# A change to a kernel

A Trainium2 kernel in Tile. Each change is traced through the code before it is run; then its result is given, and at the end why.

## The inputs

From the reference program:

~~~python
kernel_name = 'mk_flamingo_gated_d2_seqx_r8_4d34d0'
~~~

The reference program's inputs, by name, type and shape:

~~~text
x: float32 [32, 128, 128]
ctx_1024: float32 [32, 77, 128]
mask_BxS2_bf1: bool [32, 77]
g_xattn: float32 [2]
g_ffn: float32 [2]
L0_xattn_W_q: float32 [16, 128, 8]
L0_xattn_W_k: float32 [16, 128, 8]
L0_xattn_W_v: float32 [16, 128, 8]
L0_xattn_W_o: float32 [128, 128]
L0_xattn_b_o: float32 [128]
L0_ffn_w1: float32 [512, 128]
L0_ffn_conv_w: float32 [512, 1, 3]
L0_ffn_conv_b: float32 [512]
L0_ffn_w2: float32 [128, 512]
L1_xattn_g_x: float32 [128]
L1_xattn_b_x: float32 [128]
L1_xattn_g_l: float32 [128]
L1_xattn_b_l: float32 [128]
L1_xattn_Wq: float32 [128, 1024]
L1_xattn_Wkv: float32 [128, 2048]
L1_xattn_Wout: float32 [1024, 128]
L1_xattn_g_o: float32 [128]
L1_xattn_b_o: float32 [128]
L1_ffn_Wg: float32 [8, 128]
L1_ffn_W1: float32 [8, 256, 128]
L1_ffn_W2: float32 [8, 256, 128]
L1_ffn_W3: float32 [8, 128, 256]
~~~

## The kernel

This version passes the check below. Parts that the changes do not touch are left out, as marked.

~~~python
from contextlib import ExitStack
import concourse.bass as bass
import concourse.tile as tile
from concourse import bass_utils, mybir
from concourse._compat import with_exitstack
dt = mybir.dt
F32 = dt.float32
F16 = dt.float16
BF = dt.bfloat16
U8 = dt.uint8
U32 = dt.uint32
I32 = dt.int32
DRAM = bass.MemoryType.DRAM
AF = mybir.ActivationFunctionType
ALU = mybir.AluOpType
AX = mybir.AxisListType
PSUM = bass.MemoryType.PSUM
S = 128
D = 128
T = 77
H = 16
EPS = 1e-5
MAGIC = 12582912.0
BUFS = {}
BANKS = {}
PSTAG = {}
P = dict(la=0.0, wa=16.0, lb=6.0, wb=12.0, lead=0.5, pr0=1.0, pr1=8.0, prk=0.5, d1=18.0, d1w=5.0, d2=8.0)
GB = 4
N_A, N_B = 55, 21
NCH = 10
SW = 16.0
SB = 16.0
SG = 256.0
SV = 64.0
SO = 64.0
SM = 4.0
SM3 = 16.0
C_ID = 0
C_SEL = 128
C_MSK = 130
C_IOT = 160
C_JOT = 168
C_N = 232
K_NEG = 0
K_TRI = 512
K_N = 640
def const_arrays():
# ... lines 48 to 62 left out
    for j in range(4):
        k[j, K_NEG + 128 * j:K_NEG + 128 * j + 128] = -1.0
    k[:, K_TRI:K_TRI + 128] = p[:, None] < p[None, :]
    return c, k
def chunk_heads(i):
    h0 = (128 * i) // T
    h1 = min(128 * i + 127, H * T - 1) // T
    return h0, h1 - h0 + 1
class Kern:
    def __init__(self, tc, ctx, io):
        self.tc, self.nc, self.ctx, self.io = tc, tc.nc, ctx, io
        self.B = io["x"].shape[0]
        ng = self.B // GB
        cuts = {8: [0, 3, 6, 7, 8], 2: [0, 1, 2], 1: [0, 1]}.get(ng) or list(range(ng + 1))
        self.rg = list(zip(cuts[:-1], cuts[1:]))
        self.cp = ctx.enter_context(tc.tile_pool(name="const", bufs=1))
        self.wp = None
        self.dp = ctx.enter_context(tc.tile_pool(name="dram", bufs=1, space=DRAM))
        self.pp = ctx.enter_context(tc.tile_pool(name="psum", space=PSUM))
        self.n = 0
    def const(self, shape, dtype, name):
        return self.cp.tile(shape, dtype, tag=name, name=name)
    def work(self, shape, dtype, tag, bufs=2):
        self.n += 1
        bufs = BUFS.get(tag)
        return self.wp.tile(shape, dtype, tag=tag, name=f"{tag}_{self.n}", **({} if bufs is None else dict(bufs=bufs)))
    def bank(self, tag, dtype=F32, cols=512):
        self.n += 1
        bufs = BANKS.get(tag)
        return self.pp.tile([128, cols], dtype, tag=tag, name=f"{tag}_{self.n}", **({} if bufs is None else dict(bufs=bufs)))
    def pt(self):
        return self.bank("psT")
    def pm(self):
        return self.bank("psM")
    def ps(self, dtype=F32, cols=512):
        return self.bank(PSTAG.get(self.cur, "psF"), dtype, cols)
    def pss(self):
        return self.bank("psS")
    def split(self, hi, lo, src, scale=None):
        nc = self.nc
        if scale is None:
            nc.scalar.copy(hi, src)
            nc.vector.tensor_tensor(lo, src, hi, ALU.subtract)
        else:
            nc.scalar.activation(hi, src, AF.Copy, scale=scale)
            nc.vector.scalar_tensor_tensor(lo, src, scale, hi, ALU.mult, ALU.subtract)
    def mm3(self, out, lh, ll, rh, rl):
        nc = self.nc
        nc.tensor.matmul(out, lhsT=lh, rhs=rh, start=True, stop=False)
        nc.tensor.matmul(out, lhsT=lh, rhs=rl, start=False, stop=False)
        nc.tensor.matmul(out, lhsT=ll, rhs=rh, start=False, stop=True)
    def prep(self):
# ... lines 115 to 141 left out
        self.gx, self.bx, self.gl, self.bl = (cols[:, i:i + 1] for i in range(4))
        rows = self.const([128, 3, 128], F32, "vrows")
        for i, nm in enumerate(("L0_xattn_b_o", "L1_xattn_g_o", "L1_xattn_b_o")):
            nc.sync.dma_start(rows[:, i, :], io[nm].unsqueeze(0).to_broadcast([128, 128]))
        nc.vector.tensor_scalar(rows[:, 0, :], rows[:, 0, :], tgA, None, ALU.mult)
        nc.vector.tensor_scalar(rows[:, 1:3, :], rows[:, 1:3, :], tgC, None, ALU.mult)
        self.boA, self.goC, self.boC = (rows[:, i, :] for i in range(3))
        m8 = self.work([self.B, T], U8, "mask8", 1)
        nc.sync.dma_start(m8, io["mask"])
        mf = self.work([self.B, T], F32, "maskf", 1)
        nc.vector.tensor_scalar(mf, m8, 0.0, None, ALU.not_equal)
        p = self.ps()
        nc.tensor.transpose(p[:T, :self.B], mf, self.ident[:self.B, :self.B])
# ... lines 155 to 157 left out
    def prep_a(self, tgA):
# ... lines 159 to 179 left out
        self.woA = self.const([128, 128], F32, "woA")
        nc.vector.tensor_scalar(self.woA, p[:, :128], tgA, 1.0 / SW, ALU.mult, ALU.mult)
        self.vA = []
        for i in range(2):
            vh = self.const([128, NCH, 3, 9], F16, f"vAh{i}")
            vl = self.const([128, NCH, 3, 9], F16, f"vAl{i}")
            nc.vector.memset(vl, 0.0)
            nc.vector.tensor_copy(
                vh[:, :, :, 8], self.cst[:, C_MSK:C_MSK + 30].rearrange("p (c h) -> p c h", h=3))
            self.vA.append((vh, vl))
        self.sA = []
        for i in range(1):
            t = self.const([128, NCH * 128], F32, f"sA{i}")
            nc.vector.memset(t[:, H * T:], 0.0)
            self.sA.append(t)
    def ternary(self, w, n, name):
        nc = self.nc
        a = self.work([128, 1], F32, "tern_s")
        nc.vector.tensor_reduce(a, w, AX.XY, ALU.add, apply_absolute_value=True)
        ones = self.work([128, 128], F32, "tern_ones", 1)
        nc.vector.memset(ones, 1.0)
        p = self.ps()
        nc.tensor.matmul(p[:, 0:1], lhsT=ones, rhs=a, start=True, stop=True)
        mean = self.const([128, 1], F32, name + "_mean")
        nc.vector.tensor_scalar(mean, p[:, 0:1], 1.0 / 65536.0, 1e-5, ALU.mult, ALU.max)
        sc = self.const([128, 1], F32, name + "_sc")
        nc.vector.reciprocal(sc, mean)
        inv = self.const([128, 1], F32, name + "_inv")
        nc.vector.reciprocal(inv, sc)
        r = self.work([128, n, 128], F32, "tern_r")
        nc.vector.tensor_scalar(r, w, sc, MAGIC, ALU.mult, ALU.add)
        nc.vector.tensor_scalar(r, r, MAGIC, -1.0, ALU.subtract, ALU.max)
        q = self.work([128, n, 128], BF, "tern_q")
        nc.vector.tensor_scalar(q, r, 1.0, None, ALU.min)
        return q, inv
    def prep_b(self, tgB):
        nc, io = self.nc, self.io
        w = self.work([128, 4, 128], F32, "wprep4")
        nc.sync.dma_start(w, io["L0_ffn_w1"].rearrange("(c f) d -> f c d", c=4))
        q, self.inv1 = self.ternary(w, 4, "t1")
        p = self.ps(BF)
        for c in range(4):
            nc.tensor.transpose(p[:, 128 * c:128 * c + 128], q[:, c, :], self.identb)
        self.w1B = self.const([128, 4, 128], F16, "w1B")
        nc.vector.tensor_copy(self.w1B.rearrange("p c f -> p (c f)"), p)
        w = self.work([128, 4, 128], F32, "wprep4")
        nc.sync.dma_start(w, io["L0_ffn_w2"].rearrange("d (c f) -> d c f", c=4))
        q, inv2 = self.ternary(w, 4, "t2")
        p = self.ps(BF)
        for c in range(4):
            nc.tensor.transpose(p[:, 128 * c:128 * c + 128], q[:, c, :], self.identb)
        self.w2B = self.const([128, 4, 128], BF, "w2B")
        nc.vector.tensor_copy(self.w2B.rearrange("p c f -> p (c f)"), p)
        self.k2 = self.const([128, 1], F32, "k2")
        nc.vector.tensor_scalar(self.k2, inv2, tgB, 1.0 / 127.0, ALU.mult, ALU.mult)
        self.k1 = self.const([128, 1], F32, "k1")
        nc.vector.tensor_scalar(self.k1, self.inv1, 1.0 / 127.0, None, ALU.mult)
        cw = self.const([128, 4, 4], F32, "convw")
        nc.sync.dma_start(cw[:, :, 0:3], io["L0_ffn_conv_w"].rearrange("(c f) o k -> f c (o k)", c=4))
        nc.sync.dma_start(cw[:, :, 3], io["L0_ffn_conv_b"].rearrange("(c f) -> f c", c=4),
                          allow_slow_non_contiguous=True)
        nc.vector.tensor_scalar(cw[:, :, 0:3], cw[:, :, 0:3], 1.0 / SB, None, ALU.mult)
        self.cw = cw
    def prep_c(self):
        nc, io = self.nc, self.io
        self.G = [self.const([128, H, 128], F16, f"G{i}") for i in range(2)]
        self.wvC = [self.const([128, 1024], F16, f"wvC{i}") for i in range(2)]
        self.woC = [self.const([128, 8, 128], F16, f"woC{i}") for i in range(2)]
        wT = []
        for nm, sl in (("Wq", slice(0, 1024)), ("Wkv", slice(0, 1024))):
            w = self.work([128, 8, 128], F32, "wprep8")
            nc.sync.dma_start(w, io["L1_xattn_" + nm][:, sl].rearrange("d (c e) -> d c e", c=8))
            t = self.work([128, 8, 128], F32, "wT8")
            for h in range(2):
                p = self.ps()
                for c in range(4):
                    nc.tensor.transpose(p[:, 128 * c:128 * c + 128], w[:, 4 * h + c, :], self.ident)
                nc.vector.tensor_copy(t[:, 4 * h:4 * h + 4, :].rearrange("p c d -> p (c d)"), p)
            wT.append(t)
            yield
        for q in range(4):
            p = (self.ps(), self.ps())
            for j in range(4):
                h = 4 * q + j
                r = 64 * (h % 2)
                nc.tensor.matmul(p[h % 2][:, 128 * (j // 2):128 * (j // 2) + 128],
                                 lhsT=wT[0][r:r + 64, h // 2, :], rhs=wT[1][r:r + 64, h // 2, :],
                                 start=True, stop=True)
            dsts = [g[:, 4 * q:4 * q + 4, :].rearrange("p (a r) d -> p r a d", r=2) for g in self.G]
            for r in range(2):
                src = p[r][:, 0:256].rearrange("p (a d) -> p a d", a=2)
                nc.scalar.activation(dsts[0][:, r], src, AF.Copy, scale=SG)
                nc.vector.scalar_tensor_tensor(dsts[1][:, r], src, SG, dsts[0][:, r], ALU.mult, ALU.subtract)
            yield
        w = self.work([128, 1024], F32, "wprep8")
        nc.sync.dma_start(w, io["L1_xattn_Wkv"][:, 1024:2048])
        self.split(self.wvC[0], self.wvC[1], w, SV)
        w = self.work([128, 8, 128], F32, "wprep8")
        nc.sync.dma_start(w, io["L1_xattn_Wout"].rearrange("(c e) d -> e c d", c=8))
        self.split(self.woC[0], self.woC[1], w, SO)
        yield
        self.vC = []
        for i in range(4):
            vh = self.const([128, 2, 8, 66], F16, f"vCh{i}")
            vl = self.const([128, 2, 8, 66], F16, f"vCl{i}")
            nc.vector.memset(vh[:, 0, :, 64:65], 1.0)
            self.vC.append((vh, vl))
    def prep_d(self):
        nc, io = self.nc, self.io
        E = 8
        self.WD = self.dp.tile([E, 128, 1536], F16, tag="WD", name="WD")
        for e in range(E):
            w = self.work([128, 6, 128], F32, "wmoe")
            nc.sync.dma_start(w[:, 0:2, :], io["L1_ffn_W1"][e].rearrange("(c h) d -> h c d", c=2))
            nc.sync.dma_start(w[:, 2:4, :], io["L1_ffn_W2"][e].rearrange("(c h) d -> h c d", c=2))
            nc.sync.dma_start(w[:, 4:6, :], io["L1_ffn_W3"][e].rearrange("d (c h) -> d c h", c=2))
            o = self.work([128, 1536], F16, "wmoeo")
            p = self.ps()
            for c in range(4):
                nc.tensor.transpose(p[:, 128 * c:128 * c + 128], w[:, c, :], self.ident)
            self.split(o[:, 0:512], o[:, 512:1024], p, SM)
            p = self.ps()
            for c in range(2):
                nc.tensor.transpose(p[:, 128 * c:128 * c + 128], w[:, 4 + c, :], self.ident)
            self.split(o[:, 1024:1280], o[:, 1280:1536], p[:, 0:256], SM3)
            nc.sync.dma_start(self.WD[e], o)
            yield
        w = self.work([8, 128], F32, "wgprep")
        nc.sync.dma_start(w, io["L1_ffn_Wg"])
        p = self.ps()
        nc.tensor.transpose(p[:, 0:8], w, self.ident[0:8, 0:8])
        self.Wg = [self.const([128, 8], F16, f"Wg{i}") for i in range(2)]
        self.split(self.Wg[0], self.Wg[1], p[:, 0:8], SW)
        zero = self.work([128, 1024], F32, "zero", 1)
        nc.vector.memset(zero, 0.0)
        self.xs, self.ys = [], []
        for i, (g0, g1) in enumerate(self.rg):
            n = self.nblk(i)
            x = self.dp.tile([n * 128, D], F32, tag=f"xs{i}", name=f"xs{i}")
            y = self.dp.tile([n * 128, D], F32, tag=f"ys{i}", name=f"ys{i}")
            v = x.rearrange("(p r) d -> p (r d)", p=128)
            for o in range(0, n * D, 1024):
                nc.sync.dma_start(v[:, o:o + 1024], zero)
            self.xs.append(x)
            self.ys.append(y)
        self.x4 = [self.dp.tile([128, GB, D], F32, tag=f"x4_{g}", name=f"x4_{g}") for g in range(self.B // GB)]
    def nblk(self, i):
        g0, g1 = self.rg[i]
        n = 2 * (g1 - g0) * GB * S // 128 + 7
        return n + n % 2
    def ln_stats(self, src, rows=128, tag="f"):
        nc = self.nc
        mv = self.work([128, GB, 2], F32, "ln_mv" + tag, 2)
        for b in range(GB):
            st = self.work([128, 6], F32, "ln_st" + tag, 4)
            nc.vector.bn_stats(st[:rows], src[:, b, :])
            nc.vector.bn_aggr(mv[:rows, b, :], st[:rows])
        return mv[:rows, :, 0], mv[:rows, :, 1]
    def rsqrt(self, var, rows=128, mul=1.0, add=EPS, tag="f"):
        nc = self.nc
        n = var.shape[1]
        t = self.work([128, GB], F32, "rs_t" + tag, 2)
        nc.vector.tensor_scalar(t[:rows, :n], var, mul, add, ALU.mult, ALU.add)
        r = self.work([128, GB], F32, "rs_r" + tag, 2)
        nc.gpsimd.tensor_tensor(r[:rows, :n], t[:rows, :n], self.mhalf[:rows, :n], ALU.pow)
        return r[:rows, :n]
    def ln_apply(self, dst, src, m, r):
        for b in range(GB):
            self.nc.vector.tensor_scalar(dst[:, b, :], src[:, b, :], m[:, b:b + 1], r[:, b:b + 1],
                                         ALU.subtract, ALU.mult)
    def transpose4(self, src, rows=128):
        p = self.ps()
        for b in range(GB):
            self.nc.tensor.transpose(p[:, rows * b:rows * b + rows], src[:, b, :], self.ident[:rows, :rows])
        return p[:, 0:GB * rows]
    def load(self, g):
        nc = self.nc
        x = self.work([128, GB, D], F32, "x", 3)
        nc.sync.dma_start(x, self.io["x"][GB * g:GB * g + GB].rearrange("b s d -> s b d"))
        c = self.work([T, GB, D], F32, "ctx", 2)
        nc.sync.dma_start(c, self.io["ctx"][GB * g:GB * g + GB].rearrange("b t d -> t b d"))
        mk = self.work([128, GB, T], U8, "mask", 2)
        nc.sync.dma_start(
            mk.rearrange("p b t -> p (b t)"),
            self.io["mask"][GB * g:GB * g + GB].rearrange("b t -> (b t)").unsqueeze(0).to_broadcast([128, GB * T]))
        return dict(g=g, x=x, ctx=c, mask=mk)
    def gen_a(self, st):
        nc = self.nc
        x, c, g = st["x"], st["ctx"], st["g"]
        m, v = self.ln_stats(x)
        r = self.rsqrt(v)
        z = self.work([128, GB, D], F32, "fz", 5)
        self.ln_apply(z, x, m, r)
        yield
        p = self.transpose4(z)
        zh = self.work([128, 512], F16, "zh", 1)
        zl = self.work([128, 512], F16, "zl", 1)
        self.split(zh, zl, p)
        nc.gpsimd.tensor_tensor(x, x, self.boA.unsqueeze(1).to_broadcast([128, GB, D]), ALU.add)
        yield
        p = self.transpose4(c, T).rearrange("p (b t) -> p b t", t=T)
        ce = [self.work([128, GB, 204], F16, f"ce{i}", 1) for i in range(2)]
        self.split(ce[0][:, :, 0:T], ce[1][:, :, 0:T], p)
        for t in ce:
            nc.vector.tensor_copy(t[:, :, T:2 * T], t[:, :, 0:T])
            nc.vector.tensor_copy(t[:, :, 2 * T:204], t[:, :, 0:50])
        yield
        qA = self.work([128, 4, 512], F16, "qA", 1)
        kA = self.work([128, 4, GB, T], F16, "kA", 1)
        for cc in range(4):
            pq = self.ps()
            self.mm3(pq, self.wqA[0][:, cc].rearrange("p a r k -> p (a r k)"),
                     self.wqA[1][:, cc].rearrange("p a r k -> p (a r k)"), zh, zl)
            t = self.work([128, 512], F16, "qkh", 1)
            nc.scalar.copy(t, pq)
            nc.vector.scalar_tensor_tensor(qA[:, cc, :], t, self.cst[:, C_SEL:C_SEL + 1], pq, ALU.mult, ALU.add)
            yield
            pk = self.ps()
            pkv = pk[:, 0:GB * T].rearrange("p (b t) -> p b t", t=T)
            self.mm3(pkv, self.wkA[0][:, cc].rearrange("p a r k -> p (a r k)"),
                     self.wkA[1][:, cc].rearrange("p a r k -> p (a r k)"),
                     ce[0][:, :, 0:T], ce[1][:, :, 0:T])
            t = self.work([128, 512], F16, "qkh", 1)
            nc.scalar.copy(t[:, 0:GB * T], pk[:, 0:GB * T])
            nc.vector.scalar_tensor_tensor(kA[:, cc].rearrange("p b t -> p (b t)"), t[:, 0:GB * T],
                                           self.cst[:, C_SEL + 1:C_SEL + 2], pk[:, 0:GB * T], ALU.mult, ALU.add)
            yield
        prev = None
        for b in range(GB):
            yield from self.attn_a1(st, b, qA, kA, ce)
            if prev is not None:
                yield from self.attn_a3(st, *prev)
            PL = yield from self.attn_a2(b)
            prev = (b, *PL)
        yield from self.attn_a3(st, *prev)
    def attn_a1(self, st, b, qA, kA, ce):
        nc = self.nc
        sA = self.sA[0]
        vh, vl = self.vA[b % 2]
        mx = self.work([128, 4, 4], F32, "mxA")
        sv = sA[:, 0:H * T].rearrange("p (c r t) -> p r c t", r=4, t=T)
        for r in range(4):
            ps = self.ps()
            for cc in range(4):
                nc.tensor.matmul(ps[:, T * cc:T * cc + T],
                                 lhsT=qA[32 * r:32 * r + 32, cc, S * b:S * b + S],
                                 rhs=kA[32 * r:32 * r + 32, cc, b, :], start=True, stop=True)
            pv4 = ps[:, 0:4 * T].rearrange("p (c t) -> p c t", t=T)
            nc.vector.tensor_reduce(mx[:, r, :], pv4, AX.X, ALU.max)
            nc.vector.tensor_tensor(sv[:, r], pv4, mx[:, r, :].unsqueeze(2).to_broadcast([128, 4, T]), ALU.subtract)
            if r % 2:
                yield
        pv = self.ps()
        for i in range(NCH):
            h0, nh = chunk_heads(i)
            o = (128 * i) % T
            w = 24 if nh == 3 else 16
            self.mm3(pv[:, 24 * i:24 * i + w], ce[0][:, b, o:o + 128], ce[1][:, b, o:o + 128],
                     self.wvA[0][:, 8 * h0:8 * h0 + w], self.wvA[1][:, 8 * h0:8 * h0 + w])
            if i == 4:
                yield
        vm = self.work([128, NCH, 3, 8], F32, "vmA", 1)
        msk = self.cst[:, C_MSK:C_MSK + 30]
        for i0, i1, nh in self.vruns():
            nc.vector.tensor_tensor(
                vm[:, i0:i1, 0:nh, :],
                pv[:, 24 * i0:24 * i1].rearrange("p (c h k) -> p c h k", h=3, k=8)[:, :, 0:nh, :],
                msk.rearrange("p (c h) -> p c h", h=3)[:, i0:i1, 0:nh].unsqueeze(3).to_broadcast(
                    [128, i1 - i0, nh, 8]), ALU.mult)
            nc.scalar.copy(vh[:, i0:i1, 0:nh, 0:8], vm[:, i0:i1, 0:nh, :])
            nc.gpsimd.tensor_tensor(vl[:, i0:i1, 0:nh, 0:8], vm[:, i0:i1, 0:nh, :], vh[:, i0:i1, 0:nh, 0:8],
                                    ALU.subtract)
        yield
    def attn_a2(self, b):
        nc = self.nc
        sA = self.sA[0]
        P = self.work([128, NCH, 128], F32, "PA", 1)
        L = self.work([128, NCH, 128], F16, "PAl", 1)
# ... lines 458 to 501 left out
    def vruns(self):
        runs = []
        for i in range(NCH):
            nh = chunk_heads(i)[1]
            nh = min(nh, 3)
            if runs and runs[-1][2] == nh:
                runs[-1][1] = i + 1
            else:
                runs.append([i, i + 1, nh])
        return runs
    def lo_of(self, lo, p32, eng=None):
        (eng or self.nc.gpsimd).tensor_tensor(lo, p32, p32.bitcast(BF)[:, 1::2], ALU.subtract)
    def gen_b(self, st):
        nc = self.nc
# ... lines 516 to 523 left out
        am = self.work([128, GB], F32, "amaxc")
        nc.vector.tensor_scalar(am, amax, 1e-5, None, ALU.max)
        sc = self.work([128, GB], F32, "qsc")
        nc.vector.reciprocal(sc, am)
        nc.vector.tensor_scalar(sc, sc, 127.0, None, ALU.mult)
        u = self.work([128, GB, D], F32, "fz", 5)
        for b in range(GB):
            nc.vector.tensor_scalar(u[:, b, :], z[:, b, :], sc[:, b:b + 1], MAGIC, ALU.mult, ALU.add)
        isc = self.work([128, GB], F32, "qisc")
        nc.vector.tensor_scalar(isc, am, self.k1, SB, ALU.mult, ALU.mult)
# ... lines 534 to 559 left out
        for b in range(GB):
# ... lines 561 to 564 left out
            yield
        nc.vector.tensor_scalar(am2, am2, 2e-5, None, ALU.max)
        sc2 = self.work([128, GB], F32, "qsc")
        nc.vector.reciprocal(sc2, am2)
        nc.vector.tensor_scalar(sc2, sc2, 127.0, None, ALU.mult)
        isc2 = self.work([128, GB], F32, "qisc")
        nc.vector.tensor_scalar(isc2, am2, self.k2, 0.5, ALU.mult, ALU.mult)
# ... lines 572 to 592 left out
    def gen_cprep(self, st):
# ... lines 594 to 609 left out
        nc.scalar.copy(kv[0][:, :, 0:S], lt)
        nc.gpsimd.tensor_tensor(kv[1][:, :, 0:S], lt, kv[0][:, :, 0:S], ALU.subtract)
        yield
        p = self.transpose4(zc, T)
        ct = self.work([128, GB, T], F32, "fz", 5)
        nc.vector.tensor_scalar(ct.rearrange("p b t -> p (b t)"), p, self.gx, self.bx, ALU.mult, ALU.add)
        im = self.work([128, GB, T], U8, "imask", 1)
        nc.vector.tensor_scalar(im, st["mask"], 0.0, None, ALU.is_equal)
        nc.vector.copy_predicated(ct, im, lt[:, :, 0:1].to_broadcast([128, GB, T]))
        nc.scalar.copy(kv[0][:, :, S:S + T], ct)
        nc.gpsimd.tensor_tensor(kv[1][:, :, S:S + T], ct, kv[0][:, :, S:S + T], ALU.subtract)
        yield
    def unit(self, k):
        pair, r = divmod(k, 8)
        hq, j = divmod(r, 2)
        b = 2 * pair + j
        return dict(k=k, pair=pair, hq=hq, b=b, st=self.sts[b // GB], bl=b % GB)
# ... lines 627 to 641 left out
    def c_v(self, pair, hf, j, s):
# ... lines 643 to 655 left out
        else:
            mcol = self.maskT[:, b:b + 1]
            nc.scalar.activation(hi, src, AF.Copy, scale=mcol)
            nc.vector.scalar_tensor_tensor(lo, src, mcol, hi, ALU.mult, ALU.subtract)
            nc.gpsimd.tensor_copy(vh[:T, 1, :, 64], mcol.to_broadcast([T, 8]))
    def c_max(self, k, hf):
        nc = self.nc
        u = self.unit(k)
        K = S + T
# ... lines 665 to 680 left out
    def c_exp(self, k, s):
# ... lines 682 to 697 left out
        P = self.work([128, 512], F32, f"PC{s}", 2)
        nc.scalar.activation(P[:n], pt[:n], AF.Exp, scale=1.0 / (8.0 * SG))
        L = self.work([128, 512], F16, f"PCl{s}", 2)
        self.lo_of(L[:n], P[:n])
        us["P"].append(P)
        us["L"].append(L)
    def c_pv1(self, k):
        nc = self.nc
# ... lines 706 to 719 left out
    def c_pv2(self, k):
# ... lines 721 to 732 left out
        O = self.O[u["b"]]
# ... lines 734 to 739 left out
    def c_out1(self, b, hf):
        nc = self.nc
        O = self.O[b]
        if hf == 0:
            self.oT[b] = (self.work([128, 1024], F32, "oTC", 2), self.work([128, 1024], F16, "oTCl", 2))
        oT, oL = self.oT[b]
        pt = self.pm()
        for c in range(4):
            nc.tensor.transpose(pt[:, 128 * c:128 * c + 128], O[:, 128 * c:128 * c + 128], self.ident)
        nc.scalar.copy(oT[:, 512 * hf:512 * hf + 512], pt)
        self.lo_of(oL[:, 512 * hf:512 * hf + 512], oT[:, 512 * hf:512 * hf + 512])
    def c_out2(self, b):
        nc = self.nc
        oT, oL = self.oT.pop(b)
        st = self.sts[b // GB]
        po = self.pm()
        out = po[:, 0:128]
        for c in range(8):
            oh = oT[:, 128 * c:128 * c + 128].bitcast(BF)[:, 1::2]
            nc.tensor.matmul(out, lhsT=oh, rhs=self.woC[0][:, c, :], start=(c == 0), stop=False)
            nc.tensor.matmul(out, lhsT=oh, rhs=self.woC[1][:, c, :], start=False, stop=False)
        for c in range(8):
            nc.tensor.matmul(out, lhsT=oL[:, 128 * c:128 * c + 128], rhs=self.woC[0][:, c, :], start=False,
                             stop=(c == 7))
        st6 = self.work([128, 6], F32, "ln_stc", 2)
        nc.vector.bn_stats(st6, out)
        mv = self.work([128, 2], F32, "mvO")
        nc.vector.bn_aggr(mv, st6)
        k = 1.0 / (SV * SO)
        r = self.rsqrt(mv[:, 1:2], mul=k * k, tag="c")
        rk = self.work([128, 1], F32, "rk")
        nc.vector.tensor_scalar(rk, r, k, None, ALU.mult)
        z = self.work([128, D], F32, "zo", 1)
        nc.vector.tensor_scalar(z, out, mv[:, 0:1], rk, ALU.subtract, ALU.mult)
        x = st["x"][:, b % GB, :]
        nc.gpsimd.tensor_tensor(z, z, self.goC, ALU.mult)
        nc.gpsimd.tensor_tensor(x, x, self.boC, ALU.add)
        nc.gpsimd.tensor_tensor(x, x, z, ALU.add)
    def gen_d1(self, g):
        nc = self.nc
        st = self.sts[g]
        i = next(i for i, (a, b) in enumerate(self.rg) if a <= g < b)
        g0, g1 = self.rg[i]
        if g == g0:
            nb = (g1 - g0) * GB
            r = self.rt[i] = dict(
                oh=self.work([128, nb, 2, 8], F32, f"roh{nb}", 2), pf=self.work([128, nb, 8], F32, f"rpf{nb}", 2),
                pr=self.work([128, nb, 2], F32, f"rpr{nb}", 2), z=[])
            r["cnt"] = self.work([128, 8], F32, "rcnt", 3)
            nc.vector.memset(r["cnt"], 0.0)
        r = self.rt[i]
        bs = slice((g - g0) * GB, (g - g0) * GB + GB)
        x = st["x"]
        nc.sync.dma_start(self.x4[g], x)
        m, v = self.ln_stats(x, tag="d")
        rs = self.rsqrt(v, tag="d")
        z = self.work([128, GB, D], F32, "dz", 4)
        self.ln_apply(z, x, m, rs)
        r["z"].append(z)
        yield
        p = self.transpose4(z)
        zh = self.work([128, 512], F16, "dzh", 1)
        zl = self.work([128, 512], F16, "dzl", 1)
        self.split(zh, zl, p)
        yield
        pg = self.ps()
        for b in range(GB):
            sl = slice(S * b, S * b + S)
            self.mm3(pg[:, 8 * b:8 * b + 8], zh[:, sl], zl[:, sl], self.Wg[0], self.Wg[1])
        gate = self.work([128, GB, 8], F32, "gate")
        nc.vector.tensor_copy(gate.rearrange("p b e -> p (b e)"), pg[:, 0:8 * GB])
        yield
        mx = self.work([128, GB, 8], F32, "gmx")
        ix = self.work([128, GB, 8], U32, "gix")
        for b in range(GB):
            nc.vector.max(mx[:, b, :], gate[:, b, :])
            nc.vector.max_index(ix[:, b, :], mx[:, b, :], gate[:, b, :])
        ixf = self.work([128, GB, 2], F32, "gixf")
        nc.vector.tensor_copy(ixf, ix[:, :, 0:2])
        yield
        pr = r["pr"][:, bs, :]
        dlt = self.work([128, GB], F32, "gdl")
        nc.vector.tensor_tensor(dlt, mx[:, :, 1], mx[:, :, 0], ALU.subtract)
        ex = self.work([128, GB], F32, "gex")
        nc.scalar.activation(ex, dlt, AF.Exp, scale=1.0 / SW)
        nc.vector.tensor_scalar(dlt, ex, 1.0, None, ALU.add)
        nc.vector.reciprocal(pr[:, :, 0], dlt)
        nc.vector.tensor_tensor(pr[:, :, 1], pr[:, :, 0], ex, ALU.mult)
        nc.vector.tensor_scalar(pr, pr, self.tgD, 1.0 / (2.0 * SM * SM * SM3), ALU.mult, ALU.mult)
        oh = r["oh"][:, bs]
        for k in range(2):
            nc.vector.tensor_tensor(oh[:, :, k, :], self.cst[:, C_IOT:C_IOT + 8].unsqueeze(1).to_broadcast([128, GB, 8]),
                                    ixf[:, :, k:k + 1].to_broadcast([128, GB, 8]), ALU.is_equal)
        M = self.work([128, GB, 8], BF, "gM")
        nc.vector.tensor_tensor(M, oh[:, :, 0, :], oh[:, :, 1, :], ALU.add)
        yield
        pf = self.ps()
        for b in range(GB):
            for bb in range(b + 1):
                nc.tensor.matmul(pf[:, 8 * b:8 * b + 8], lhsT=self.tri if bb == b else self.ones, rhs=M[:, bb, :],
                                 start=(bb == 0), stop=(bb == b))
        for b in range(GB):
            nc.tensor.matmul(pf[:, 8 * GB:8 * GB + 8], lhsT=self.ones, rhs=M[:, b, :], start=(b == 0), stop=(b == GB - 1))
        nc.vector.tensor_tensor(r["pf"][:, bs, :], pf[:, 0:8 * GB].rearrange("p (b e) -> p b e", e=8),
                                r["cnt"].unsqueeze(1).to_broadcast([128, GB, 8]), ALU.add)
        cnt = self.work([128, 8], F32, "rcnt", 3)
        nc.vector.tensor_tensor(cnt, pf[:, 8 * GB:8 * GB + 8], r["cnt"], ALU.add)
        r["cnt"] = cnt
        yield
    def gen_d2(self, i):
        nc = self.nc
        r = self.rt.pop(i)
        g0, g1 = self.rg[i]
        nb, n = (g1 - g0) * GB, self.nblk(i)
        ti = self.work([128, 8], I32, "rti")
        nc.vector.tensor_scalar(ti, r["cnt"], 127.0, None, ALU.add)
        nc.vector.tensor_scalar(ti, ti, 7, None, ALU.arith_shift_right)
        nbf = self.work([128, 8], F32, "rnb")
        nc.vector.tensor_copy(nbf, ti)
        inc = self.work([128, 8], F32, "rinc")
        nc.vector.tensor_tensor_scan(inc, self.ones[:, 0:8], nbf, 0.0, ALU.mult, ALU.add)
        base = self.work([128, 8], F32, "rbase")
        nc.vector.tensor_tensor(base, inc, nbf, ALU.subtract)
        nc.vector.tensor_scalar(base, base, 128.0, None, ALU.mult)
        cmp = self.work([1, 40, 8], F32, "rcmp", 1)
        nc.vector.tensor_tensor(cmp[:, 0:n, :], self.cst[0:1, C_JOT:C_JOT + n].unsqueeze(2).to_broadcast([1, n, 8]),
                                inc[0:1].unsqueeze(1).to_broadcast([1, n, 8]), ALU.is_ge)
        ej = self.work([1, 64], F32, "rej", 1)
        nc.vector.tensor_reduce(ej[:, 0:n], cmp[:, 0:n, :], AX.X, ALU.add)
        eji = self.work([1, 64], I32, "reji", 2)
        nc.vector.tensor_scalar(eji[:, 0:n], ej[:, 0:n], 7.0, None, ALU.min)
        t = self.work([128, nb, 8], F32, "rt", 1)
        nc.vector.tensor_tensor(t, r["pf"], base.unsqueeze(1).to_broadcast([128, nb, 8]), ALU.add)
        sl = self.work([128, nb, 2], F32, "rsl", 1)
        for k in range(2):
            u = self.work([128, nb, 8], F32, "ru", 2)
            nc.vector.tensor_tensor(u, r["oh"][:, :, k, :], t, ALU.mult)
            nc.vector.tensor_reduce(sl[:, :, k], u, AX.X, ALU.add)
        si = self.work([128, nb, 2], I32, "rsi", 2)
        nc.vector.tensor_copy(si, sl)
        yield
        xs, ys = self.xs[i], self.ys[i]
        for b in range(nb):
            for k in range(2):
                nc.gpsimd.indirect_dma_start(
                    xs, bass.IndirectOffsetOnAxis(ap=si[:, b, k:k + 1].bitcast(U32), axis=0),
                    r["z"][b // GB][:, b % GB, :], None)
            yield
        np_ = n // 2
        B = {}
        for q in range(np_ + 2):
            if 0 <= q - 2 < np_:
                self.block_3(i, q - 2, B)
                yield
            if q < np_:
                self.block_1(i, q, eji, B)
                yield
            if 0 <= q - 1 < np_:
                yield from self.block_2(q - 1, B)
        pr = r["pr"]
        for g in range(g0, g1):
            x = self.work([128, GB, D], F32, "xr", 1)
            nc.sync.dma_start(x, self.x4[g])
            for b in range(GB):
                bb = (g - g0) * GB + b
                for k in range(2):
                    y = self.work([128, D], F32, "yr", 4)
                    nc.gpsimd.indirect_dma_start(
                        y, None, ys, bass.IndirectOffsetOnAxis(ap=si[:, bb, k:k + 1].bitcast(U32), axis=0))
                    nc.vector.scalar_tensor_tensor(x[:, b, :], y, pr[:, bb, k:k + 1], x[:, b, :], ALU.mult, ALU.add)
                yield
            nc.sync.dma_start(self.io["out"][GB * g:GB * g + GB].rearrange("b s d -> s b d"), x)
    def block_1(self, i, q, eji, B):
        nc = self.nc
        ws = []
        for c in range(2):
            v = nc.sync.value_load(eji[0:1, 2 * q + c:2 * q + c + 1], min_val=0, max_val=7)
            w = self.work([128, 1536], F16, "mw", 4)
            nc.sync.dma_start(w, self.WD[bass.ds(v, 1)].rearrange("o p n -> p (o n)"))
            ws.append(w)
        xb = self.work([128, 2, D], F32, "mxb", 2)
        nc.sync.dma_start(xb, self.xs[i][256 * q:256 * q + 256].rearrange("(c p) d -> p c d", c=2))
        p = self.ps()
        for c in range(2):
            nc.tensor.transpose(p[:, 128 * c:128 * c + 128], xb[:, c, :], self.ident)
        xh = self.work([128, 256], F16, "mxh", 2)
        xl = self.work([128, 256], F16, "mxl", 2)
        self.split(xh, xl, p[:, 0:256])
        B[q] = dict(w=ws, xh=xh, xl=xl)
    def block_2(self, q, B):
        nc = self.nc
        d = B[q]
        hs = []
        for m in range(2):
            p = self.ps()
            for c in range(2):
                w = d["w"][c]
                for hc in range(2):
                    o = 256 * m + 128 * hc
                    self.mm3(p[:, 256 * c + 128 * hc:256 * c + 128 * hc + 128], w[:, o:o + 128],
                             w[:, 512 + o:512 + o + 128], d["xh"][:, 128 * c:128 * c + 128],
                             d["xl"][:, 128 * c:128 * c + 128])
            hs.append(p)
            if m == 0:
                th = self.work([128, 512], F32, "mth", 2)
                nc.scalar.activation(th, p, AF.Tanh, scale=0.5 / SM)
                u = th
                nc.vector.scalar_tensor_tensor(u, th, 1.0, p, ALU.add, ALU.mult)
            yield
        gg = u
        nc.vector.tensor_tensor(gg, u, hs[1], ALU.mult)
        gh = self.work([128, 512], F16, "mgh", 2)
        gl = self.work([128, 512], F16, "mgl", 2)
        nc.scalar.copy(gh, gg)
        nc.gpsimd.tensor_tensor(gl, gg, gh, ALU.subtract)
        d["gh"], d["gl"] = gh, gl
    def block_3(self, i, q, B):
        nc = self.nc
        d = B.pop(q)
        p = self.ps()
        for c in range(2):
            w = d["w"][c]
            out = p[:, 128 * c:128 * c + 128]
            for hc in range(2):
                o = 256 * c + 128 * hc
                w3 = w[:, 1024 + 128 * hc:1152 + 128 * hc]
                nc.tensor.matmul(out, lhsT=d["gh"][:, o:o + 128], rhs=w3, start=(hc == 0), stop=False)
                nc.tensor.matmul(out, lhsT=d["gh"][:, o:o + 128], rhs=w[:, 1280 + 128 * hc:1408 + 128 * hc],
                                 start=False, stop=False)
                nc.tensor.matmul(out, lhsT=d["gl"][:, o:o + 128], rhs=w3, start=False, stop=(hc == 1))
        yb = self.work([128, 2, D], F32, "myb", 1)
        nc.scalar.copy(yb.rearrange("p c d -> p (c d)"), p[:, 0:256])
        nc.sync.dma_start(self.ys[i][256 * q:256 * q + 256].rearrange("(c p) d -> p c d", c=2), yb)
    def pieces_c(self, k, n):
        yield
        if k + 2 < n and k + 2 >= 0:
            for hf in range(2):
                self.c_max(k + 2, hf)
                yield
        for s in range(2):
            if 0 <= k + 1 < n:
                self.c_exp(k + 1, s)
                yield
        if 0 <= k < n:
            self.c_pv1(k)
            yield
        kq = k + 4
        if 0 <= kq < n:
            self.c_q(kq - kq % 2, kq % 2)
            yield
        kv = k + 4
        if 0 <= kv < n:
            pair, r = divmod(kv, 8)
            hf, r = divmod(r, 4)
            self.c_v(pair, hf, r % 2, r // 2)
            yield
        if 0 <= k < n:
            self.c_pv2(k)
            yield
            u = self.unit(k)
            b = u["b"]
            if u["hq"] in (1, 3):
                self.c_out1(b, u["hq"] // 2)
                yield
        if 0 <= k - 1 < n:
            u = self.unit(k - 1)
            if u["hq"] == 3:
                self.c_out2(u["b"])
                yield
    def stream(self, gen, label, per):
        return Stream(self, gen, label, per)
    def run(self, stages="abcd"):
        self.cur = "P"
        self.wp = self.ctx.enter_context(self.tc.tile_pool(name="work"))
        ng = self.B // GB
        self.rt = {}
        self.sts, self.qq, self.us, self.O, self.oT = {}, {}, {}, {}, {}
        self.sts[0] = self.load(0)
        tg = self.prep()
        self.prep_a(tg[0])
        def stream_b(g):
            if "b" in stages:
                yield from self.gen_b(self.sts[g])
            if "c" in stages:
                yield from self.gen_cprep(self.sts[g])
        def stream_a(g):
            if g + 1 < ng:
                self.sts[g + 1] = self.load(g + 1)
            if "a" in stages:
                yield from self.gen_a(self.sts[g])
        def stream_p():
            self.prep_b(tg[2])
            yield
            yield from self.prep_c()
            if "d" in stages:
                yield from self.prep_d()
        pr = self.stream(stream_p(), "P", 1)
        if "c" not in stages:
            pr.finish()
        fa = [self.stream(stream_a(g), "A", N_A) for g in range(ng)]
        fb = [self.stream(stream_b(g), "B", N_B) for g in range(ng)]
        d1 = [self.stream(self.gen_d1(g), "D", 6) for g in range(ng)] if "d" in stages else []
        d2 = [self.stream(self.gen_d2(i), "E", self.n_d2(i)) for i in range(len(self.rg))] if "d" in stages else []
        n = 4 * self.B if "c" in stages else 0
        wa = [(16 * g - P["lb"] - P["wb"] - P["la"] - P["wa"], P["wa"]) for g in range(ng)]
        wb = [(16 * g - P["lb"] - P["wb"], P["wb"]) for g in range(ng)]
        w1 = [(16 * g + P["d1"], P["d1w"]) for g in range(ng)]
        w2 = []
        for i, (g0, g1) in enumerate(self.rg):
            t0 = 16 * g1 + P["d2"]
            t1 = 16 * self.rg[i + 1][1] + P["d2"] - 2.0 if i + 1 < len(self.rg) else t0 + 16.0
            w2.append((t0, t1 - t0))
        def advance(t):
            for g in range(ng):
                fa[g].advance((t - wa[g][0]) / wa[g][1])
                if t > wb[g][0]:
                    fa[g].finish()
                fb[g].advance((t - wb[g][0]) / wb[g][1])
                if t >= 16 * g - 4:
                    fb[g].finish()
            for q, (t0, w) in zip(d1 + d2, w1 + w2):
                q.advance((t - t0) / w)
# ... lines 1062 to 1086 left out
    def n_d2(self, i):
        g0, g1 = self.rg[i]
        return 1 + (g1 - g0) * GB * 2 + self.nblk(i) // 2 * 4
class Stream:
    def __init__(self, kern, gen, label, per_group):
        self.kern, self.gen, self.label, self.per, self.done = kern, gen, label, per_group, 0
    def advance(self, target):
        while self.done < target * self.per:
            self.kern.cur = self.label
            end = next(self.gen, "end") == "end"
            self.kern.cur = "C"
            if end:
                return
            self.done += 1
    def finish(self):
        self.advance(1e9)
@with_exitstack
def tile_kernel(ctx: ExitStack, tc: tile.TileContext, io, stages="abcd"):
    Kern(tc, ctx, io).run(stages)
_NAMES = {"ctx_1024": "ctx", "mask_BxS2_bf1": "mask"}
def kernel(**inputs):
    import numpy as _np
    import concourse.bacc as _bacc
    import concourse.tile as _tile
    from concourse import mybir as _mybir
    from concourse.bass_utils import run_bass_kernel_spmd as _run
    nc = _bacc.Bacc("TRN2", target_bir_lowering=False, num_devices=1)
    arrays, io = {}, {}
    for name, a in list(inputs.items()) + list(zip(("cst", "cst2"), const_arrays())):
# ... lines 1116 to 1119 left out
        io[_NAMES.get(name, name)] = nc.dram_tensor(
            f"in_{name}_dram", a.shape, _mybir.dt.from_np(a.dtype), kind="ExternalInput").ap()
    shape = tuple(inputs["x"].shape)
    io["out"] = nc.dram_tensor("out_0_dram", shape, _mybir.dt.from_np(_np.dtype("float32")),
# ... lines 1124 to 1129 left out
~~~

## The check

Each version is built for the chip and then run in the instruction-level simulator with its race detector on. The run must end, and the outputs must be finite and agree with the reference within bounds. A version can fail by a data race, a semaphore race, a deadlock, NaN or inf, wrong values, a read of memory that it has not written, or a refusal by the build. The simulator fills memory that was never written with NaN and refuses most reads of bytes that still belong to an earlier tile. Tile gives a tile its slot at its first write; tiles of one tag take their slots in the order in which the code first writes them, while other ready work may be reordered; a deadlock over slots is found when the kernel is built. The race detector takes semaphore waits and drains, with what follows from them, as order. Queue order serves between TensorE's matmuls and transposes, except in the row-tile case below; on another engine it does not order a compute instruction's write after an earlier compute instruction's read, whatever the distance. It also counts as data races, when nothing orders them, two engines on one PSUM bank and 32-partition quadrant, reads included; two matmuls from different row tiles of one tiling mode into one bank and quadrant; and two Pool instructions in which different Q7 cores both read or both write the same 16 partitions, the cores being counted from each operand's start partition. A wait on an engine's compute instruction covers its earlier compute instructions. Most reads of SBUF or PSUM bytes last written under another tensor's name are refused, padding included.

## Change 1, to the kernel above

~~~diff
--- before.py
+++ after.py
@@ -879,11 +879,15 @@
         nc.vector.tensor_copy(si, sl)
         yield
         xs, ys = self.xs[i], self.ys[i]
+        sc = []
         for b in range(nb):
             for k in range(2):
-                nc.gpsimd.indirect_dma_start(
+                q = nc.gpsimd.indirect_dma_start(
                     xs, bass.IndirectOffsetOnAxis(ap=si[:, b, k:k + 1].bitcast(U32), axis=0),
-                    r["z"][b // GB][:, b % GB, :], None)
+                    r["z"][b // GB][:, b % GB, :], None).ins
+                for p in sc:
+                    self.tc.declare_no_dep(q, p, reason="rows of different tokens are different rows")
+                sc.append(q)
             yield
         np_ = n // 2
         B = {}
~~~

### Trace

1. The diff has one hunk, in `gen_d2`. It adds a Python list `sc`, keeps each scatter's instruction as `q` through `.ins`, and calls `declare_no_dep(q, p, ...)` against every earlier scatter of the same call. It touches the DRAM tile `xs` (tag `xs{i}`), the index tile `si` (tag `rsi`) and the sources `r["z"]` (tag `dz`). No tile, shape, PSUM bank or operand is added.

2. Names. `sc` is new in `gen_d2`. `q` is rebound by `for q in range(np_ + 2)`, after the last scatter. `p` has no other use in `gen_d2`. The list is local to each generator, so scatters of range i are never paired with those of another range, which write another tile.

3. Edges removed. With `ng` = 8, `cuts` = [0, 3, 6, 7, 8], so `nb` = 12, 12, 4, 4 and the scatter counts are 24, 24, 8, 8. Trip (b=0, k=0) finds `sc` empty and keeps all its edges. Trip (0, 1) drops the edge to (0, 0). Trip (5, 1) declares 11 pairs; trip (11, 1) declares 23. Scatters only read `si` and `z`, so the only edges between them are write-after-write on `xs`. The Trainium skill, DMA: Bandwidth & Descriptors, states that DMAs on one queue are not ordered and only the completion semaphore gives order. The scatters can therefore be in flight together.

4. Can two scatters write the same row? The row is `sl = sum_e oh[k] * (pf + base)`. `M = oh0 + oh1` counts both choices of a token. `tri` is `p[:, None] < p[None, :]`, so as `lhsT` it sums partitions strictly before the token. Blocks `bb < b` use `self.ones`, and `r["cnt"]` adds earlier groups. So `pf[token, e]` is the number of earlier assignments to e, from 0 to cnt_e − 1, distinct per token.

5. Do expert regions overlap? `ti = (cnt + 127) >> 7` gives the blocks per expert, and `base = 128 * (inc − nbf)` is the exclusive sum. Counts 130, 0, 5 give blocks 2, 0, 1 and bases 0, 256, 256: expert 0 uses rows 0 to 129, expert 1 none, expert 2 rows 256 to 260. Counts are integers up to 1536 in fp32 and `M` holds small integers in bf16, so all is exact.

6. Bounds. Range 0 has 3072 assignments, 24 full blocks plus at most 7 from rounding; `nblk` = 24 + 7 = 31, raised to 32, giving 4096 rows. The last range has 1024 assignments, and 8 + 7 = 15 becomes 16. Every row fits.

7. Can k=0 and k=1 of one token share a row? Both read the same `t`, so they collide only if `ix[:, b, 0]` equals `ix[:, b, 1]`. That needs an exact fp32 tie of the top two gate values and `max_index` returning one index twice; the Trainium skill does not say how ties resolve. The gate is `mm3` of normalised activations, where a tie is unlikely, and both writes would carry the same `z` row.

8. Zero fill against scatters. `prep_d` writes `nc.sync.dma_start(v[:, o:o + 1024], zero)`: 32·128/1024 = 4 DMAs for range 0, covering all of `xs`. Before the change, later scatters could be ordered after the fill through the chain. The fill is not in `sc`, so no declaration names it, and each scatter addresses the whole of `xs`. Also, trip (0, 0) waits for the fill at issue on the Pool sequencer, and later scatters issue after it.

9. Readers. `block_1` has `nc.sync.dma_start(xb, self.xs[i][256 * q:256 * q + 256]...)`: rows 0 to 255 first, 3840 to 4095 at q = 15. It needs all 24 scatters complete, and the last one no longer implies the others. No declaration names this read, so its read-after-write edges are not waived. It is safe if Tile's access history keeps all 24 writers; how it keeps them is not printed.

10. Slot reuse. `si` and each `dz` tile are released after all accessors, scatters included, and these releases are untouched. Removing edges cannot close a cycle. Semaphores for the concurrent DMAs are assigned by Tile; no manual wait exists here. `run` is partly left out, and the hunk adds no `yield`, so `n_d2` pacing is unchanged.

11. Weighing. No fault is certain. The possible ones are a data race at the `xb` load of step 9, then a race report if the detector charges each scatter with all of `xs` instead of its rows, then a tie in step 7. The riskiest new access is the unordered scatters into `xs`, closed by `t = r["pf"] + base`, which gives each assignment its own row. The forecast is a pass.

Verdict before the run: it passes the check (chance of passing: 77 in 100).

### Result

The version failed with a data race.

~~~text
RaceCondition: Single-core race (core 0)
WRITE(xs0_3883) without proper synchronization with prior op READ(xs0_3883) that updates DMAHW0_49 to 224, but this WRITE only waited on DMAHW0_49 >= 192. Both are SDMA packets (numbered per (queue, engine) ring, over the whole run, in the order their producers registered them): prior is packets on HWDGE queue of SP (qSPDynamicHW) engines 0,1,2,3,4,5,6,7,8,9,10,11,12,13,14,15 (#104 on engine 0); current is packet #17 on SWDGE queue 0 (qPoolDynamic) engine 1: different DMA queues, and nothing but a waited semaphore orders packets across queues. Remedy: wait the earlier DMA's semaphore before is [cut]
Prior Instruction I-12375 :  SP DMACopy wait:S[DMAHW0_49]>=208 out=[dt.float32@mxb_2360_12374_set:[[256, 128], [128, 2], [1, 128]]] in=[dt.float32@xs0_3883_set+32768:[[128, 128], [16384, 2], [1, 128]]] queue=qSPDynamicHW mode=Copy oob_is_err=True cce_op=AluOpType.bypass single_packet=False ant_dge_precooked=True  update:S[DMAHW0_49]+=16
Current Instruction I-11935 :  PL DMACopy wait:S[DMASW1_49]>=32 out=[dt.float32@xs0_3883_set:[[128, 4096], [1, 128]]] in=[dt.float32@dz_1950_10195_set:[[512, 128], [1, 128]], dt.uint32@rsi_2137_11220_set+16:[[24, 128], [1, 1]], R[Pool_last_index_11933]] queue=qPoolDynamic mode=Copy oob_is_err=True cce_op=AluOpType.bypass single_packet=False ant_dge_precooked=False  update:S[DMASW1_49]+=16
~~~

## Trying a fix

Step 9 found it. The `xb` load I-12375 at +32768 (row 256, q = 1) read `xs0` while scatter I-11935, index offset 16 in `rsi` (b = 8, k = 0), was unfinished. The last scatter must again imply all others; rewriting `si` before it supplies that.

~~~diff
--- before.py
+++ after.py
@@ -883,4 +883,7 @@
         for b in range(nb):
             for k in range(2):
+                if b == nb - 1 and k == 1:
+                    nc.vector.tensor_copy(si, sl)
+                    sc = []
                 q = nc.gpsimd.indirect_dma_start(
                     xs, bass.IndirectOffsetOnAxis(ap=si[:, b, k:k + 1].bitcast(U32), axis=0),
~~~

The second `tensor_copy(si, sl)` writes what every earlier scatter reads, so it waits for all 23 (or 7) to complete; the last scatter reads its result, and the `xb` loads wait for that scatter. The others stay unchained. Values and space are unchanged, and `sl` merely lives longer. The risks are a scatter reordered ahead of the one that waits for the zero fill, and a row conflict between scatters that this race hid; both look small. Chance of passing: 80 in 100.

The patched version passed the check.

The run confirms that the rewrite of `si` closes the race; the patched version was not run on a chip. The fault is cured, at the price of the last scatter's overlap with the others. "The last scatter must again imply all others" is too strong: an edge from each scatter to each `xb` load would also do. The order of scatters after (0, 0) behind the zero fill was not tested alone; an edge from each fill DMA to each scatter would mend it.

## Why change 1 failed

The rule is in the Trainium skill, DMA: Bandwidth & Descriptors: a DMA that reads what another wrote has to wait for that DMA's completion semaphore. Before the change each scatter waited for the one before, so a load that waited for the last was ordered after all. That Tile gives a reader an edge only to the latest full writer is inferred. A chip would be harmed (not run): a load that runs early reads zero fill in place of token rows.

The trace in hindsight. Step 9 reached the place and noted that "the last one no longer implies the others". It then left the matter at "It is safe if Tile's access history keeps all 24 writers", and step 11 forecast a pass on that unchecked condition. Step 9 also argued that the read's edges stand because no declaration names it, which did not order the load after every scatter. Step 11 took `t = r["pf"] + base` as the closing line, but that separates scatters from each other only, not from readers. The printed code gave reason to count the load as open: every scatter names the whole of `xs`, so a later one may replace an earlier one as the writer that the load waits for, and the change adds no edge from a scatter to the `xb` load.

Step 8 assumed that "later scatters issue after" trip (0, 0). Without their edges they are ready work that Tile may reorder, so that closure is unsupported, although the patched version passed without mending it. The second suspicion, a report between scatters, did not arise: the patched version keeps `declare_no_dep` for all scatters but the last of a range. It keeps the tie case of step 7 too, except for the last pair of a range, which the rewrite of `si` orders. The 24 scatters of step 3 and the 4096 rows of step 6 hold.

To carry over. When `declare_no_dep` removes the edges among several DMAs that write one tile, list every order the chain carried, to later readers and from earlier fills. Look for a printed edge, or a path through other instructions, between each pair that can touch the same bytes, and count a missing one as an open race.
